# A change to a kernel

A Trainium2 kernel in raw Bass. Each change is traced through the code before it is run; then its result is given, and at the end why.

## The inputs

The reference program's inputs, by name, type and shape:

~~~text
x: float32 [32, 128, 256]
ctx_1024: float32 [32, 128, 256]
L0_xattn_w_q: float32 [256, 256]
L0_xattn_b_q: float32 [256]
L0_xattn_w_k: float32 [256, 256]
L0_xattn_b_k: float32 [256]
L0_xattn_w_v: float32 [256, 256]
L0_xattn_b_v: float32 [256]
L0_xattn_w_o: float32 [256, 256]
L0_xattn_b_o: float32 [256]
L0_ffn_router: float32 [256, 8]
L0_ffn_experts_gate: float32 [8, 256, 128]
L0_ffn_experts_up: float32 [8, 256, 128]
L0_ffn_experts_down: float32 [8, 128, 256]
L0_ffn_shared_gate: float32 [256, 256]
L0_ffn_shared_up: float32 [256, 256]
L0_ffn_shared_down: float32 [256, 256]
L1_xattn_rel_emb: float32 [1024, 16]
L1_xattn_wq: float32 [256, 256]
L1_xattn_bq: float32 [256]
L1_xattn_wk: float32 [256, 256]
L1_xattn_bk: float32 [256]
L1_xattn_wv: float32 [256, 256]
L1_xattn_bv: float32 [256]
L1_xattn_wo: float32 [256, 256]
L1_xattn_bo: float32 [256]
L1_ffn_w1: float32 [1024, 256]
L1_ffn_conv_w: float32 [1024, 1, 3]
L1_ffn_conv_b: float32 [1024]
L1_ffn_w2: float32 [256, 1024]
~~~

## The kernel

This version passes the check below. Parts that the changes do not touch are left out, as marked.

~~~python
import math
from contextlib import ExitStack
import concourse.bass as bass
from concourse import mybir
from concourse.alu_op_type import AluOpType as ALU
F32 = mybir.dt.float32
BF16 = mybir.dt.bfloat16
F16 = mybir.dt.float16
ACT = mybir.ActivationFunctionType
X = mybir.AxisListType.X
P = 128
D = 256
C = D // P
H = 16
DK = D // H
# ... lines 16 to 18 left out
PARTS = 3
# ... lines 20 to 25 stand in the diff
ACT_SCALE = 2.0 ** 10
TAP_SCALE = 2.0 ** 13
LN_EPS = 1e-5
ROUND = 12582912.0
MAXLEN = 512
ATT = ["L0_xattn_w_q", "L0_xattn_w_k", "L0_xattn_w_v", "L0_xattn_w_o",
# ... lines 32 to 45 left out
def at(ap, index):
    return ap[:, bass.ds(index, 1), :].rearrange("p o n -> p (o n)")
def lay_out(nc, ctx, net):
    def sb(name, shape, dt=F32):
        return ctx.enter_context(nc.sbuf_tensor(name, shape, dt))
    net.bank = [ctx.enter_context(nc.psum_tensor(f"bank{i}", [P, 512], F32)) for i in range(8)]
    nb = net.nb
    net.x = sb("x_all", [P, nb, D])
    net.moments = sb("moments_all", [P, nb, 2])
# ... lines 55 to 60 stand in the diff
    net.w_dequant = sb("w_dequant", [P, 2])
    net.conv_w = sb("conv_w", [P, C, 3, 2, HID], F16)
    net.conv_bias = sb("conv_bias", [P, HID], BF16)
    net.half_scale = sb("half_scale", [P, 1])
    net.half_scale_127 = sb("half_scale_127", [P, 1])
    net.rel = sb("rel", [P, 2 * P], BF16)
    net.bias_col = sb("bias_col", [P, C, 4])
    net.bias_row = sb("bias_row", [P, 4, D])
    net.prob_bias = sb("prob_bias", [P, 1])
    net.id_f = sb("id_f", [P, P])
# ... lines 71 to 81 stand in the diff
        w_abs = sb("w_abs", [P, 2])
        w_mean = sb("w_mean", [P, 2])
        w_scale = sb("w_scale", [P, 2])
        rel_raw = sb("rel_raw", [P, 2, DK])
        rel_r1 = sb("rel_r1", [P, 2, DK])
        rel_r2 = sb("rel_r2", [P, 2, DK])
# ... lines 88 to 99 stand in the diff
        consts = sem("consts")
        att_done = sem("att_done")
        att_copied = sem("att_copied")
        abs_done = sem("abs_done")
        mean_done = sem("mean_done")
        dve = sem("dve")
        w12_quantised = sem("w12_quantised")
# ... lines 107 to 110 left out
        bias_ordered = sem("bias_ordered")
# ... lines 112 to 136 stand in the diff
                act.dma_start(rel_raw[:, :, :], ins["L1_xattn_rel_emb"][MAXLEN - P + 1:MAXLEN + P + 1, :]
                              .rearrange("(c p) d -> p c d", p=P)).then_inc(small_loaded, 16)
                for n, name in enumerate(BIASES):
                    act.dma_start(bias_raw[n:n + 1, :], ins[name].rearrange("(a n) -> a n", a=1)).then_inc(small_loaded, 16)
                for n, name in enumerate(ROW_BIASES):
                    act.dma_start(net.bias_row[:, n, :], ins[name].partition_broadcast(P)).then_inc(rows_loaded, 16)
# ... lines 143 to 148 stand in the diff
                    quarter = 0.25 if m in (0, 4) else 1.0
# ... lines 150 to 179 left out
            def _(pool):
                nc.gpsimd.memset(net.id_f[:, :], 0.0).then_inc(zeroed, 1)
                nc.gpsimd.memset(net.id_b[:, :], 0.0).then_inc(zeroed, 1)
                nc.gpsimd.memset(net.pick[:, :, :], 0.0).then_inc(zeroed, 1)
# ... lines 184 to 189 stand in the diff
                for m in (net.id_f, net.id_b):
                    nc.gpsimd.affine_select(out=m[:, :], in_=m[:, :], compare_op=ALU.not_equal, fill=1.0, base=0,
                                            pattern=[[-1, P]], channel_multiplier=1).then_inc(consts, 1)
                for part in range(PARTS):
                    pool.wait_ge(zeroed, 3 + part)
                    nc.gpsimd.affine_select(out=net.pick[:, :, :], in_=net.pick[:, :, :], compare_op=ALU.not_equal,
# ... lines 196 to 208 stand in the diff
                nc.vector.tensor_scalar(w_mean[:, :], net.bank[7][:, 0:2], 1.0 / (HID * D), 1e-5, ALU.mult, ALU.max).then_inc(dve, 1)
                v.wait_ge(dve, 1)
# ... lines 211 to 252 stand in the diff
                        pe.wait_ge(att_copied, m - 3)
                    for c in range(C):
                        for o in range(C):
# ... lines 256 to 263 stand in the diff
                    dst = net.bank[4 + n][:, :].bitcast(BF16)
                    for c in range(HC):
                        if n < 2:
                            src = w_q[:, 0, c * D + n * P:c * D + (n + 1) * P]
# ... lines 268 to 283 left out
def project(nc, net, layer, with_context, ins):
    tag = f"p{layer}"
    pairs = net.nb // 2
# ... lines 287 to 289 left out
    nj = len(jobs)
    values = [(2, 0, net.v_scr[0]), (6, 2, net.v_scr[1])] if with_context else []
    with ExitStack() as ctx:
        def sb(name, shape, dt=F32):
            return ctx.enter_context(nc.sbuf_tensor(f"{tag}_{name}", shape, dt))
        sem = Semaphores(nc, tag)
# ... lines 296 to 299 left out
        parts = [sb(f"parts{j}", [P, 2, PARTS, C * 2 * P], BF16) for j in range(nj)]
        rest = [sb(f"rest{j}", [P, 2, C * 2 * P]) for j in range(nj)]
# ... lines 302 to 311 left out
        part_a = [sem(f"part_a{j}") for j in range(nj)]
        rest1 = [sem(f"rest1_{j}") for j in range(nj)]
        part_b = [sem(f"part_b{j}") for j in range(nj)]
        part_c = [sem(f"part_c{j}") for j in range(nj)]
        val_read = [sem(f"val_read{j}") for j in range(len(values))]
        val_rest = [sem(f"val_rest{j}") for j in range(len(values))]
        val_b = [sem(f"val_b{j}") for j in range(len(values))]
# ... lines 319 to 328 stand in the diff
            def _(sp):
                def load(p, u):
                    sp.dma_start(ctx_in[:, u, :, :], ins["ctx_1024"].rearrange("(n b) p d -> n p b d", b=2)[bass.ds(p, 1)]
                                 .rearrange("n p b d -> p (n b) d")).then_inc(ctx_loaded[u], 16)
                def store(p, u):
                    for j, (_, _, scr, _) in enumerate(jobs):
                        sp.wait_ge(part_c[j], p + 1)
                        sp.wait_ge(part_b[j], p + 1)
                        sp.dma_start(scr.rearrange("n k p t -> n p k t")[bass.ds(p, 1)].rearrange("n p k t -> p (n k) t"),
                                     parts[j][:, u, :, :]).then_inc(stored[u], 16)
# ... lines 339 to 343 left out
                if with_context:
                    load(0, 0)
                    load(1, 1)
# ... lines 347 to 356 stand in the diff
                    for u in range(2):
# ... lines 358 to 361 left out
                for u in range(2):
                    sp.wait_ge(stored[u], per_store * (pairs // 2))
                    if values:
                        sp.wait_ge(val_stored[u], 16 * len(values) * (pairs // 2))
            @block.vector
            def _(v):
                def norm(p, u, first):
                    if not first:
                        v.wait_ge(xT_done, p - 1)
                    for s in range(2):
# ... lines 372 to 380 stand in the diff
                            v.wait_ge(part_c[j], p - 1)
# ... lines 382 to 388 stand in the diff
                        v.wait_ge(val_done[j], p + 1)
                        if not first:
# ... lines 391 to 393 left out
                        nc.vector.tensor_tensor(val[j][:, u, :, :].rearrange("p (b h) w -> p b h w", b=2), product, row,
                                                ALU.add).then_inc(val_read[j], 1)
# ... lines 396 to 414 left out
                    v.wait_ge(ones, 4 * len(values))
# ... lines 416 to 430 stand in the diff
                    for j in range(len(values)):
                        act.wait_ge(val_rest[j], p + 1)
                        nc.scalar.activation(val_parts[j][:, u, :, 1, 0:DK], val[j][:, u, :, :], ACT.Copy).then_inc(val_b[j], 1)
                def work(p, u, first, t):
# ... lines 435 to 437 left out
                    nc.scalar.activation(xT[:, u, :, :].rearrange("p c t -> p (c t)"), bank_x[:, :], ACT.Copy).then_inc(xT_copied, 1)
                    if with_context:
# ... lines 440 to 442 left out
                        nc.scalar.activation(cT[:, u, :, :].rearrange("p c t -> p (c t)"), bank_c[:, :], ACT.Copy).then_inc(cT_copied, 1)
                    if not (isinstance(p, int) and p == 0):
                        value_part_b(p - 1, 1 - u)
                    if not first:
                        act.wait_ge(stored[u], per_store * t)
                    for j, (_, bias, _, order) in enumerate(jobs):
# ... lines 449 to 455 stand in the diff
                    work(u, u, True, 0)
                with act.Fori(1, pairs // 2) as t:
# ... lines 458 to 477 left out
            def _(pe):
# ... lines 479 to 496 left out
                def products(p, u, first):
                    pe.wait_ge(xT_copied, p + 1)
                    for j, (m, _, _, _) in enumerate(jobs):
# ... lines 500 to 510 stand in the diff
                        if not first:
# ... lines 512 to 542 left out
def ge(engine, semaphore, value):
    if not (isinstance(value, int) and value <= 0):
        engine.wait_ge(semaphore, value)
def apart(engine, semaphore, value):
    ge(engine, semaphore, value)
    if not isinstance(value, int):
        engine.nop(nofuse=True)
def attend(nc, net, layer):
    tag = f"a{layer}"
    nb = net.nb
    pos = layer == 1
    m_out = 4 * layer + 3
    with ExitStack() as ctx:
        def sb(name, shape, dt=F32):
            return ctx.enter_context(nc.sbuf_tensor(f"{tag}_{name}", shape, dt))
        sem = Semaphores(nc, tag)
# ... lines 559 to 572 left out
        stats = sb("stats", [P, 6])
        agg = sb("agg", [P, 2])
# ... lines 575 to 587 left out
        shifted = sem("shifted")
# ... lines 589 to 598 left out
        x_biased = sem("x_biased")
# ... lines 600 to 606 stand in the diff
        bank_s = net.bank[0:2]
        bank_t = net.bank[2:4]
        bank_pv = net.bank[4]
# ... lines 610 to 625 left out
        with nc.Block() as block:
# ... lines 627 to 800 left out
            def _(act):
# ... lines 802 to 854 left out
# ... lines 855 to 860 stand in the diff
                    pool.wait_ge(max_done, 4 * k + 4)
                    apart(pool, rows_done, k - 1)
                    nc.gpsimd.tensor_copy(a, neg_max[:, b, :]).then_inc(neg_step, 1)
                    pool.wait_ge(neg_step, 3 * k + 1)
                    nc.gpsimd.tensor_tensor(neg_rest[:, :], neg_max[:, b, :], a, ALU.subtract).then_inc(neg_step, 1)
                    apart(pool, neg_step, 3 * k + 2)
                    nc.gpsimd.tensor_copy(bb, neg_rest[:, :]).then_inc(neg_step, 1)
                    pool.wait_ge(neg_step, 3 * k + 3)
# ... lines 869 to 874 stand in the diff
                        nc.gpsimd.tensor_tensor(x_bias[:, u % 2, :], at(net.x, n), net.bias_row[:, 2 * layer + 1, :], ALU.add).then_inc(x_biased, 1)
                    for q in range(QUADS):
                        if do_s and q == (3 if pos else 2):
                            negative_parts(k, u)
# ... lines 879 to 887 stand in the diff
                    return ap[:, 4 * q:4 * q + 4, :]
                def maximum(k, u, q):
# ... lines 890 to 893 left out
                    nc.vector.tensor_reduce(neg_max[:, u % 2, 4 * q:4 * q + 4], src, X, ALU.max, negate=True).then_inc(max_done, 1)
# ... lines 895 to 922 left out
                def moments(n):
                    apart(v, ln, 2 * n + 1)
                    nc.vector.bn_aggr(agg[:, :], stats[:, :]).then_inc(ln, 1)
# ... lines 926 to 928 left out
                def slot(k, u, t):
# ... lines 930 to 962 left out
                    else:
# ... lines 964 to 978 left out
                        if do_o:
                            moments(n)
# ... lines 981 to 988 stand in the diff
    with ExitStack() as ctx:
        def sb(name, shape, dt=F32):
# ... lines 991 to 1009 stand in the diff
# ... lines 1010 to 1027 left out
        left = sb("left", [P, 16])
# ... lines 1029 to 1035 stand in the diff
        tap_scaled = sem("tap_scaled")
# ... lines 1037 to 1041 left out
        scaling = sem("scaling")
        largest_turned = sem("largest_turned")
        largest_spread = sem("largest_spread")
        w_high = sem("w_high")
        w_low = sem("w_low")
# ... lines 1047 to 1055 left out
        down_done = sem("down_done")
# ... lines 1057 to 1063 stand in the diff
        bank_g = [net.bank[1], net.bank[3], net.bank[1]]
        bank_u = [net.bank[2], net.bank[4], net.bank[1]]
# ... lines 1066 to 1074 stand in the diff
            with engine.Fori(1, nb // 2 - 1) as t:
# ... lines 1076 to 1079 left out
        def active(k):
            static = isinstance(k, int)
            return not static or k < nb, not static or k >= 1, not static or k < nb - 1
# ... lines 1083 to 1101 stand in the diff
                def turn(k, u):
# ... lines 1103 to 1107 left out
                def route_logits(k, u):
                    pe.wait_ge(xT_copied, k + 1)
                    for c in range(C):
# ... lines 1111 to 1124 stand in the diff
                    pe.wait_ge(acts_ready, 3 * k + n + 1)
                    ge(pe, actsT_copied, 3 * k + n - (0 if n == 0 else 1))
                    for e in range(lo, hi):
                        i = nc.tensor.transpose(bank_a[n % 2][:, (e - lo) * P:(e - lo + 1) * P], acts[:, e, :], net.id_f[:, :])
                    i.then_inc(actsT_done, 1)
                def sum_down(k, n):
                    lo, hi = UNITS[n]
# ... lines 1132 to 1134 left out
                    for e in range(lo, hi):
                        i = nc.tensor.matmul(bank_o[:, 0:D], actsT[:, e, :], down[:, e, :], start=(e == 0), stop=(e == NC - 1))
                    i.then_inc(down_done, 1)
                def slot(k, u):
# ... lines 1139 to 1146 stand in the diff
                        sum_down(k - 1, 1)
                        sum_down(k - 1, 2)
                    if units:
# ... lines 1150 to 1154 left out
                        sum_down(k, 0)
# ... lines 1156 to 1167 stand in the diff
            def _(act):
                def copy_x(k, u):
                    act.wait_ge(xT_done, k + 1)
                    ge(act, unit_done, 3 * k - 3)
                    nc.scalar.activation(x_parts[:, u, 0, :, :].rearrange("p c t -> p (c t)"), bank_x[:, 0:D], ACT.Copy,
                                         scale=ACT_SCALE).then_inc(x_high, 1)
                    nc.scalar.activation(xT[:, u, :, :].rearrange("p c t -> p (c t)"), bank_x[:, 0:D], ACT.Copy).then_inc(xT_copied, 1)
                def route_exp(k):
                    act.wait_ge(route, 9 * k + 2)
                    nc.scalar.activation(expd[:, :], logits, ACT.Exp, bias=neg_top[:, :], accum_out=exp_sum[:, :]).then_inc(exp_ready, 1)
# ... lines 1178 to 1188 left out
                def slot(k, u):
                    units, end, after = active(k)
# ... lines 1191 to 1194 left out
                    if units:
# ... lines 1196 to 1200 left out
                        copy_acts(k, 1)
# ... lines 1202 to 1212 stand in the diff
                def subtract(out, in0, in1):
                    nc.gpsimd.tensor_tensor(out, in0, in1, ALU.subtract).then_inc(tap_work, 1)
# ... lines 1215 to 1217 left out
                nc.gpsimd.tensor_scalar(flat, flat, tap_scale[:, 0:1], None, ALU.mult).then_inc(tap_work, 1)
                nc.gpsimd.tensor_scalar(bias_all[:, :], bias_all[:, :], tap_scale[:, 1:2], None, ALU.mult).then_inc(tap_work, 1)
# ... lines 1220 to 1234 left out
                for part, values in enumerate((taps_high, taps_low)):
                    for c in range(C):
# ... lines 1237 to 1245 stand in the diff
                    ge(v, xT_done, k - 1)
                    nc.vector.tensor_scalar(normed[:, u, :], at(net.x, k), at(net.moments[:, :, 0:1], k), at(net.rstd, k),
                                            ALU.subtract, ALU.mult).then_inc(normed_ready, 1)
# ... lines 1249 to 1302 left out
                def slot(k, u):
# ... lines 1304 to 1314 left out
                    if after:
                        lower_x(k + 1, 1 - u)
                        route_begin(k + 1)
# ... lines 1318 to 1344 stand in the diff
                                            apply_absolute_value=True).then_inc(tap_scaled, 1)
                    v.wait_ge(tap_scaled, 1)
                    nc.vector.tensor_scalar(tap_step[:, 1:2], tap_step[:, 0:1], 1e-6, 1.0 / TAP_SCALE, ALU.max, ALU.mult).then_inc(tap_scaled, 1)
                    v.wait_ge(tap_scaled, 2)
                    nc.vector.reciprocal(tap_scale[:, 0:1], tap_step[:, 1:2]).then_inc(tap_scaled, 1)
                    nc.vector.tensor_scalar(tap_step[:, 2:3], tap_step[:, 1:2], net.w_dequant[:, 0:1], 1.0 / ACT_SCALE, ALU.mult, ALU.mult).then_inc(tap_scaled, 1)
                    v.wait_ge(tap_scaled, 4)
                    nc.vector.reciprocal(tap_scale[:, 1:2], tap_step[:, 2:3]).then_inc(tap_scaled, 1)
                    nc.vector.tensor_scalar(net.half_scale[:, :], tap_step[:, 2:3], 0.5, None, ALU.mult).then_inc(tap_scaled, 1)
# ... lines 1354 to 1356 left out
                v.wait_ge(filled, 2)
# ... lines 1358 to 1370 stand in the diff
    with ExitStack() as ctx:
        def sb(name, shape, dt=F32):
            return ctx.enter_context(nc.sbuf_tensor(f"f_{name}", shape, dt))
        sem = Semaphores(nc, "f")
# ... lines 1375 to 1417 left out
        bank_o = net.bank[6]
# ... lines 1419 to 1603 left out
def build(nc, ins, out):
    net = Net()
    net.nb = ins["x"].shape[0]
    pairs = net.nb // 2
    net.q_scr = [nc.dram_tensor(f"q_scratch{n}", (pairs, PARTS, P, C * 2 * P), BF16, kind="Internal").ap() for n in range(2)]
    net.k_scr = [nc.dram_tensor(f"k_scratch{n}", (pairs, PARTS, P, C * 2 * P), BF16, kind="Internal").ap() for n in range(2)]
# ... lines 1610 to 1619 stand in the diff
def kernel(**inputs):
# ... lines 1621 to 1625 left out
    arrays, ins = {}, {}
    for name, value in inputs.items():
        a = _np.ascontiguousarray(value)
        arrays[f"in_{name}_dram"] = a
        ins[name] = nc.dram_tensor(f"in_{name}_dram", a.shape, _mybir.dt.from_np(a.dtype), kind="ExternalInput").ap()
    shape = inputs["x"].shape
# ... lines 1632 to 1634 left out
~~~

## The check

Each version is built for the chip and then run in the instruction-level simulator with its race detector on. The run must end, and the outputs must be finite and agree with the reference within bounds. A version can fail by a data race, a semaphore race, a deadlock, NaN or inf, wrong values, a read of memory that it has not written, or a refusal by the build. The simulator fills memory that was never written with NaN and refuses most reads of bytes that still belong to an earlier tile.

## Change 1, to the kernel above

~~~diff
--- before.py
+++ after.py
@@ -20,6 +20,7 @@
 ROWS = 6 * DK
 NE = 8
 DE = 128
+PIECES = 10
 HID = 1024
 HC = HID // P
 HALF = HID // 2
@@ -55,6 +56,7 @@
     net.var_eps = sb("var_eps_all", [P, nb, 1])
     net.rstd = sb("rstd_all", [P, nb, 1])
     net.minus_half = sb("minus_half", [P, nb, 1])
+    net.eps = sb("eps", [P, 1])
     net.wT = sb("wT", [P, 8, C, D])
     net.w1T = sb("w1T", [P, C, HID], BF16)
     net.w2T = sb("w2T", [P, HC, D], BF16)
@@ -71,11 +73,38 @@
     net.id_b = sb("id_b", [P, P], BF16)
     net.ones_b = sb("ones_b", [P, P], BF16)
     net.pick = sb("pick", [PARTS * H, H, P], BF16)
+def lay_out_experts(nc, ctx, net):
+    def sb(name, shape, dt=F32):
+        return ctx.enter_context(nc.sbuf_tensor(name, shape, dt))
+    net.w_pieces = sb("w_pieces", [P, PIECES, 512])
+    net.down = sb("down", [P, NE + C, D])
+    net.router = sb("router", [P, C, NE])
+    net.piece_max = sb("piece_max", [P, net.nb // 2, 1])
+    net.moe_loaded = nc.alloc_semaphore("moe_loaded")
+    net.ups_loaded = nc.alloc_semaphore("ups_loaded")
+def load_experts(engine, net, ins):
+    for n in range(PIECES):
+        c = n % 2
+        s = slice(c * P, (c + 1) * P)
+        piece = net.w_pieces[:, n, :]
+        if n < 8:
+            name = ("L0_ffn_experts_gate", "L0_ffn_experts_up")[n // 2 % 2]
+            lo = 4 * (n // 4)
+            engine.dma_start(piece.rearrange("p (e d) -> p e d", e=4), ins[name][lo:lo + 4, s, :].rearrange("e p d -> p e d")).then_inc(net.ups_loaded, 16)
+        else:
+            engine.dma_start(piece[:, 0:D], ins["L0_ffn_shared_gate"][s, :]).then_inc(net.ups_loaded, 16)
+            engine.dma_start(piece[:, D:2 * D], ins["L0_ffn_shared_up"][s, :]).then_inc(net.ups_loaded, 16)
+    engine.dma_start(net.router[:, :, :], ins["L0_ffn_router"].rearrange("(c p) e -> p c e", p=P)).then_inc(net.moe_loaded, 16)
+    for c in range(C):
+        engine.dma_start(net.down[:, NE + c, :], ins["L0_ffn_shared_down"][c * P:(c + 1) * P, :]).then_inc(net.moe_loaded, 16)
+    engine.dma_start(net.down[:, 0:NE, :], ins["L0_ffn_experts_down"].rearrange("e p d -> p e d")).then_inc(net.moe_loaded, 16)
 def prepare(nc, net, ins):
     with ExitStack() as ctx:
         def sb(name, shape, dt=F32):
             return ctx.enter_context(nc.sbuf_tensor(name, shape, dt))
         sem = Semaphores(nc, "w")
+        nb = net.nb
+        quarters = [slice(n * nb // 4, (n + 1) * nb // 4) for n in range(4)]
         raw = sb("raw_att", [P, 8, C, D])
         w_raw = sb("w_raw", [P, 2, 2048])
         w_q = sb("w_q", [P, 2, 2048], BF16)
@@ -88,12 +117,11 @@
         rel_parts = sb("rel_parts", [P, 2, 6, DK], BF16)
         bias_raw = sb("bias_raw", [4, D])
         bias_apart = sb("bias_apart", [4, C, P])
-        stats = sb("stats0", [P, 4, 6])
+        stats = sb("stats0", [P, nb // 4, 6])
         ones_f = sb("ones_f", [P, P])
-        agg = sb("agg0", [P, 4, 2])
         att_loaded = sem("att_loaded")
         w12_loaded = sem("w12_loaded")
-        x_loaded = sem("x_loaded")
+        x_loaded = [sem(f"x_loaded{n}") for n in range(4)]
         small_loaded = sem("small_loaded")
         rows_loaded = sem("rows_loaded")
         zeroed = sem("zeroed")
@@ -112,25 +140,24 @@
         bias_done = sem("bias_done")
         small_copied = sem("small_copied")
         ln_stats = sem("ln_stats")
-        ln_aggregated = sem("ln_aggregated")
         ln = sem("ln")
         var_ready = sem("var_ready")
-        nb = net.nb
+        shifted = sem("shifted")
         with nc.Block() as block:
             @block.sync
             def _(sp):
-                for m in range(8):
-                    sp.dma_start(raw[:, m, :, :], ins[ATT[m]].rearrange("(c p) i -> p c i", p=P)).then_inc(att_loaded, 16)
                 sp.dma_start(w_raw[:, 0, :].rearrange("p (c i) -> p c i", c=HC),
                              ins["L1_ffn_w1"].rearrange("(c p) i -> p c i", p=P)).then_inc(w12_loaded, 16)
                 sp.dma_start(w_raw[:, 1, :].rearrange("p (c i) -> p c i", c=C),
                              ins["L1_ffn_w2"].rearrange("(c p) i -> p c i", p=P)).then_inc(w12_loaded, 16)
+                for n, s in enumerate(quarters):
+                    sp.dma_start(net.x[:, s, :], ins["x"][s].rearrange("b p d -> p b d")).then_inc(x_loaded[n], 16)
+                for m in range(8):
+                    sp.dma_start(raw[:, m, :, :], ins[ATT[m]].rearrange("(c p) i -> p c i", p=P)).then_inc(att_loaded, 16)
+                load_experts(sp, net, ins)
+                sp.wait_ge(att_loaded, 128)
                 for n in range(4):
-                    s = slice(n * nb // 4, (n + 1) * nb // 4)
-                    sp.dma_start(net.x[:, s, :], ins["x"][s].rearrange("b p d -> p b d")).then_inc(x_loaded, 16)
-                for s in (att_loaded,):
-                    sp.wait_ge(s, 128)
-                sp.wait_ge(x_loaded, 64)
+                    sp.wait_ge(x_loaded[n], 16)
                 sp.wait_ge(w12_loaded, 32)
             @block.scalar
             def _(act):
@@ -143,6 +170,9 @@
                 act.wait_ge(small_loaded, 80)
                 nc.scalar.activation(bias_apart[:, :, :].rearrange("n o (d h) -> n o d h", d=DK),
                                      bias_raw[:, :].rearrange("n (h o d) -> n o d h", o=C, d=DK), ACT.Copy).then_inc(bias_ordered, 1)
+                act.wait_ge(dve, 2)
+                for n in range(2):
+                    nc.scalar.activation(w_raw[:, n, :], w_raw[:, n, :], ACT.Copy, bias=ROUND, scale=w_scale[:, n:n + 1]).then_inc(shifted, 1)
                 for m in range(8):
                     act.wait_ge(att_done, m + 1)
                     src = net.bank[m % 4][:, :]
@@ -184,6 +214,7 @@
                 nc.gpsimd.memset(ones_f[:, :], 1.0).then_inc(consts, 1)
                 nc.gpsimd.memset(net.ones_b[:, :], 1.0).then_inc(consts, 1)
                 nc.gpsimd.memset(net.conv_bias[:, :], 0.0).then_inc(consts, 1)
+                nc.gpsimd.memset(net.eps[:, :], LN_EPS).then_inc(consts, 1)
                 nc.gpsimd.memset(net.minus_half[:, :, :], -0.5).then_inc(consts, 1)
                 nc.gpsimd.memset(net.prob_bias[:, :], math.log(2.0 ** 13)).then_inc(consts, 1)
                 pool.wait_ge(zeroed, 3)
@@ -196,13 +227,23 @@
                                             fill=1.0, base=-part * H, pattern=[[-1, H], [0, P]],
                                             channel_multiplier=1).then_inc(zeroed, 1)
                 pool.wait_ge(zeroed, 6)
-                pool.wait_ge(var_ready, 1)
-                pool.wait_ge(consts, 7)
-                nc.gpsimd.tensor_tensor(net.rstd[:, :, 0], net.var_eps[:, :, 0], net.minus_half[:, :, 0], ALU.pow).then_inc(consts, 1)
                 pool.wait_ge(consts, 8)
+                for n, s in enumerate(quarters):
+                    pool.wait_ge(var_ready, n + 1)
+                    nc.gpsimd.tensor_tensor(net.rstd[:, s, 0], net.var_eps[:, s, 0], net.minus_half[:, s, 0], ALU.pow).then_inc(consts, 1)
+                pool.wait_ge(consts, 12)
             @block.vector
             def _(v):
-                step = 0
+                def moments(n):
+                    s = quarters[n]
+                    v.wait_ge(x_loaded[n], 16)
+                    for b in range(s.start, s.stop):
+                        nc.vector.bn_stats(stats[:, b - s.start, :], net.x[:, b, :]).then_inc(ln_stats, 1)
+                    for b in range(s.start, s.stop):
+                        v.wait_ge(ln_stats, b + 1)
+                        nc.vector.bn_aggr(net.moments[:, b, :], stats[:, b - s.start, :]).then_inc(ln, 1)
+                    v.wait_ge(ln, s.stop)
+                    nc.vector.tensor_scalar(net.var_eps[:, s, 0], net.moments[:, s, 1], LN_EPS, None, ALU.add).then_inc(var_ready, 1)
                 v.wait_ge(w12_loaded, 32)
                 nc.vector.tensor_reduce(w_abs[:, :], w_raw[:, :, :], X, ALU.add, apply_absolute_value=True).then_inc(abs_done, 1)
                 v.wait_ge(mean_done, 1)
@@ -211,42 +252,35 @@
                 nc.vector.reciprocal(w_scale[:, :], w_mean[:, :]).then_inc(dve, 1)
                 v.wait_ge(dve, 2)
                 nc.vector.reciprocal(net.w_dequant[:, :], w_scale[:, :]).then_inc(dve, 1)
+                moments(0)
                 for n in range(2):
-                    nc.vector.tensor_scalar(w_raw[:, n, :], w_raw[:, n, :], w_scale[:, n:n + 1], 1.0, ALU.mult, ALU.min).then_inc(dve, 1)
-                    v.wait_ge(dve, 4 + 2 * n)
-                    nc.vector.tensor_scalar(w_raw[:, n, :], w_raw[:, n, :], -1.0, ROUND, ALU.max, ALU.add).then_inc(dve, 1)
-                    v.wait_ge(dve, 5 + 2 * n)
-                    nc.vector.tensor_scalar(w_q[:, n, :], w_raw[:, n, :], -ROUND, None, ALU.add).then_inc(w12_quantised, 1)
-                v.wait_ge(dve, 7)
+                    v.wait_ge(shifted, n + 1)
+                    nc.vector.tensor_scalar(w_raw[:, n, :], w_raw[:, n, :], -ROUND, 1.0, ALU.add, ALU.min).then_inc(dve, 1)
+                    v.wait_ge(dve, 4 + n)
+                    nc.vector.tensor_scalar(w_q[:, n, :], w_raw[:, n, :], -1.0, None, ALU.max).then_inc(w12_quantised, 1)
+                moments(1)
                 v.wait_ge(small_loaded, 80)
                 ra, rb, rc = (rel_parts[:, :, n, :] for n in (2, 1, 0))
                 nc.vector.tensor_copy(ra, rel_raw[:, :, :]).then_inc(dve, 1)
+                v.wait_ge(dve, 6)
+                nc.vector.tensor_tensor(rel_r1[:, :, :], rel_raw[:, :, :], ra, ALU.subtract).then_inc(dve, 1)
+                v.wait_ge(dve, 7)
+                nc.vector.tensor_copy(rb, rel_r1[:, :, :]).then_inc(dve, 1)
                 v.wait_ge(dve, 8)
-                nc.vector.tensor_tensor(rel_r1[:, :, :], rel_raw[:, :, :], ra, ALU.subtract).then_inc(dve, 1)
+                nc.vector.tensor_tensor(rel_r2[:, :, :], rel_r1[:, :, :], rb, ALU.subtract).then_inc(dve, 1)
                 v.wait_ge(dve, 9)
-                nc.vector.tensor_copy(rb, rel_r1[:, :, :]).then_inc(dve, 1)
-                v.wait_ge(dve, 10)
-                nc.vector.tensor_tensor(rel_r2[:, :, :], rel_r1[:, :, :], rb, ALU.subtract).then_inc(dve, 1)
-                v.wait_ge(dve, 11)
                 nc.vector.tensor_copy(rc, rel_r2[:, :, :]).then_inc(rel_ready, 1)
                 nc.vector.tensor_copy(rel_parts[:, :, 3, :], rb).then_inc(rel_ready, 1)
                 nc.vector.tensor_copy(rel_parts[:, :, 4, :], ra).then_inc(rel_ready, 1)
                 nc.vector.tensor_copy(rel_parts[:, :, 5, :], ra).then_inc(rel_ready, 1)
-                v.wait_ge(x_loaded, 64)
-                with v.Fori(0, nb // 4) as t:
-                    for i in range(4):
-                        nc.vector.bn_stats(stats[:, i, :], at(net.x, 4 * t + i)).then_inc(ln_stats, 1)
-                    for i in range(4):
-                        apart(v, ln_stats, 4 * t + i + 1)
-                        nc.vector.bn_aggr(agg[:, i, :], stats[:, i, :]).then_inc(ln_aggregated, 1)
-                    v.wait_ge(ln_aggregated, 4 * t + 4)
-                    nc.vector.tensor_copy(net.moments[:, bass.ds(4 * t, 4), :], agg[:, :, :]).then_inc(ln, 1)
-                v.wait_ge(ln, nb // 4)
-                nc.vector.tensor_scalar(net.var_eps[:, :, 0], net.moments[:, :, 1], LN_EPS, None, ALU.add).then_inc(var_ready, 1)
-                v.wait_ge(var_ready, 1)
+                moments(2)
+                moments(3)
+                v.wait_ge(var_ready, 4)
             @block.tensor
             def _(pe):
-                pe.wait_ge(consts, 7)
+                pe.wait_ge(consts, 8)
+                pe.wait_ge(abs_done, 1)
+                nc.tensor.matmul(net.bank[7][:, 0:2], ones_f[:, :], w_abs[:, :], start=True, stop=True).then_inc(mean_done, 1)
                 pe.wait_ge(att_loaded, 128)
                 for m in range(8):
                     if m >= 4:
@@ -256,8 +290,6 @@
                             i = nc.tensor.transpose(net.bank[m % 4][:, (c * C + o) * P:(c * C + o + 1) * P],
                                                     raw[:, m, o, c * P:(c + 1) * P], net.id_f[:, :])
                     i.then_inc(att_done, 1)
-                pe.wait_ge(abs_done, 1)
-                nc.tensor.matmul(net.bank[7][:, 0:2], ones_f[:, :], w_abs[:, :], start=True, stop=True).then_inc(mean_done, 1)
                 pe.wait_ge(w12_quantised, 2)
                 pe.wait_ge(dve, 1)
                 for n in range(4):
@@ -319,10 +351,12 @@
         val_c = [sem(f"val_c{j}") for j in range(len(values))]
         val_stored = [sem(f"val_stored{i}") for i in range(2)]
         ones = sem("ones")
+        slices = sem("slices")
         stored = [sem(f"stored{i}") for i in range(2)]
         per_store = 16 * nj
         bank_x, bank_c = net.bank[0], net.bank[1]
-        bank_j = net.bank[2:2 + nj]
+        both = not with_context
+        bank_j = [[net.bank[2 + j], net.bank[3 if both else 2 + j]] for j in range(nj)]
         bank_v = net.bank[5:7]
         with nc.Block() as block:
             @block.sync
@@ -347,10 +381,10 @@
                 def work(p, u):
                     if not (isinstance(p, int) and p == 0):
                         store_values(p - 1, 1 - u)
-                    store(p, u)
                     if with_context and not (isinstance(p, int) and p >= pairs - 2):
                         sp.wait_ge(cT_done, p + 1)
                         load(p + 2, u)
+                    store(p, u)
                 for u in range(2):
                     work(u, u)
                 with sp.Fori(1, pairs // 2 - 1) as t:
@@ -372,9 +406,17 @@
                         i = nc.vector.tensor_scalar(normed[:, u, s, :], at(net.x, 2 * p + s), at(net.moments[:, :, 0:1], 2 * p + s),
                                                     at(net.rstd, 2 * p + s), ALU.subtract, ALU.mult)
                     i.then_inc(normed_ready, 1)
+                def largest(p):
+                    if isinstance(p, int) and p == 0:
+                        v.wait_ge(net.ups_loaded, 16 * (PIECES + C))
+                    width = PIECES * 512 // pairs
+                    every = net.w_pieces[:, :, :].rearrange("p n w -> p (n w)").rearrange("p (n w) -> p n w", w=width)
+                    nc.vector.tensor_reduce(at(net.piece_max, p), at(every, p), X, ALU.max, apply_absolute_value=True).then_inc(slices, 1)
                 def work(p, u, first, t):
                     if not (isinstance(p, int) and p == 0):
                         value_part_c(p - 1, 1 - u)
+                    if with_context:
+                        largest(p)
                     for j, (_, bias, _, _) in enumerate(jobs):
                         v.wait_ge(part_a[j], p + 1)
                         if not first:
@@ -382,7 +424,7 @@
                         for o in range(C):
                             s = slice(o * 2 * P, (o + 1) * 2 * P)
                             i = nc.vector.scalar_tensor_tensor(
-                                out=rest[j][:, u, s], in0=bank_j[j][:, s], scalar=net.bias_col[:, o, bias:bias + 1],
+                                out=rest[j][:, u, s], in0=bank_j[j][u][:, s], scalar=net.bias_col[:, o, bias:bias + 1],
                                 in1=parts[j][:, u, jobs[j][3].index(0), s], op0=ALU.add, op1=ALU.subtract)
                         i.then_inc(rest1[j], 1)
                     for j, (_, bias, _) in enumerate(values):
@@ -416,15 +458,17 @@
                 norm(0, 0, True)
                 norm(1, 1, True)
                 for u in range(2):
+                    norm(2 + u, u, False)
                     work(u, u, True, 0)
-                    norm(2 + u, u, False)
                 with v.Fori(1, pairs // 2 - 1) as t:
                     for u in range(2):
+                        norm(2 * t + u + 2, u, False)
                         work(2 * t + u, u, False, t)
-                        norm(2 * t + u + 2, u, False)
                 for u in range(2):
                     work(pairs - 2 + u, u, False, pairs // 2 - 1)
                 value_part_c(pairs - 1, 1)
+                if with_context:
+                    v.wait_ge(slices, pairs)
             @block.scalar
             def _(act):
                 def value_part_b(p, u):
@@ -449,7 +493,7 @@
                         act.wait_ge(proj_done[j], p + 1)
                         for o in range(C):
                             s = slice(o * 2 * P, (o + 1) * 2 * P)
-                            i = nc.scalar.activation(parts[j][:, u, order.index(0), s], bank_j[j][:, s], ACT.Identity,
+                            i = nc.scalar.activation(parts[j][:, u, order.index(0), s], bank_j[j][u][:, s], ACT.Identity,
                                                      bias=net.bias_col[:, o, bias:bias + 1])
                         i.then_inc(part_a[j], 1)
                 for u in range(2):
@@ -500,11 +544,10 @@
                         src = xT if j == 0 else cT
                         if j == 1:
                             pe.wait_ge(cT_copied, p + 1)
-                        if not first:
-                            pe.wait_ge(rest1[j], p)
+                        ge(pe, rest1[j], p - both)
                         for o in range(C):
                             for c in range(C):
-                                i = nc.tensor.matmul(bank_j[j][:, o * 2 * P:(o + 1) * 2 * P], net.wT[:, m, c, o * P:(o + 1) * P],
+                                i = nc.tensor.matmul(bank_j[j][u][:, o * 2 * P:(o + 1) * 2 * P], net.wT[:, m, c, o * P:(o + 1) * P],
                                                      src[:, u, c, :], start=(c == 0), stop=(c == C - 1))
                         i.then_inc(proj_done[j], 1)
                     for j, (m, _, _) in enumerate(values):
@@ -600,7 +643,6 @@
         x_added = sem("x_added")
         ln = sem("ln")
         stats_ready = sem("stats_ready")
-        var_ready = sem("var_ready")
         final = sem("final")
         pos_done = sem("pos_done")
         pos_copied = sem("pos_copied")
@@ -855,6 +897,11 @@
                 pipeline(act, nb, slot)
             @block.gpsimd
             def _(pool):
+                def deviation(n):
+                    pool.wait_ge(stats_ready, n + 1)
+                    nc.gpsimd.tensor_tensor(at(net.var_eps, n), at(net.moments[:, :, 1:2], n), net.eps[:, :], ALU.add).then_inc(final, 1)
+                    pool.wait_ge(final, 2 * n + 1)
+                    nc.gpsimd.tensor_tensor(at(net.rstd, n), at(net.var_eps, n), net.minus_half[:, 0, :], ALU.pow).then_inc(final, 1)
                 def negative_parts(k, u):
                     b = u % 2
                     a, bb, c = (neg_parts[:, b, n, :] for n in range(PARTS))
@@ -869,6 +916,8 @@
                     nc.gpsimd.tensor_tensor(c, neg_rest[:, :], bb, ALU.subtract).then_inc(neg_ready, 1)
                 def slot(k, u, t):
                     do_s, do_e, do_o = active(k, u, t)
+                    if not isinstance(k, int) or k >= 3:
+                        deviation(k - 3)
                     if do_o:
                         n = k - 2
                         ge(pool, x_added, n - 1)
@@ -879,9 +928,8 @@
                         if do_e and LOW[q] == "pool":
                             make_low(nc.gpsimd, pool, k - 1, u, q)
                 pipeline(pool, nb, slot)
-                pool.wait_ge(var_ready, 1)
-                nc.gpsimd.tensor_tensor(net.rstd[:, :, 0], net.var_eps[:, :, 0], net.minus_half[:, :, 0], ALU.pow).then_inc(final, 1)
-                pool.wait_ge(final, 1)
+                deviation(nb - 1)
+                pool.wait_ge(final, 2 * nb)
             @block.vector
             def _(v):
                 def quad(ap, q):
@@ -981,8 +1029,6 @@
                             keep_moments(n)
                 pipeline(v, nb, slot)
                 v.wait_ge(stats_ready, nb)
-                nc.vector.tensor_scalar(net.var_eps[:, :, 0], net.moments[:, :, 1], LN_EPS, None, ALU.add).then_inc(var_ready, 1)
-                v.wait_ge(var_ready, 1)
         sem.release()
 def experts(nc, net, ins):
     nb = net.nb
@@ -991,19 +1037,13 @@
             return ctx.enter_context(nc.sbuf_tensor(f"m_{name}", shape, dt))
         sem = Semaphores(nc, "m")
         NC = NE + C
-        gate = sb("gate", [P, C, NE, DE])
-        up = sb("up", [P, C, NE, DE])
-        shared = sb("shared", [P, C, 2, D])
-        gate_parts = sb("gate_parts", [P, C, 2, NE, DE], F16)
-        up_parts = sb("up_parts", [P, C, 2, NE, DE], F16)
-        shared_parts = sb("shared_parts", [P, C, 2, 2, D], F16)
-        largest = sb("largest", [P, 4])
+        w_parts = sb("w_parts", [P, 2, PIECES, 512], F16)
+        largest = sb("largest", [P, 1])
         largest_row = sb("largest_row", [1, 1])
         ones_row = sb("ones_row", [1, P])
         w_scale = sb("w_scale", [P, 1])
         w_step = sb("w_step", [P, 5])
-        down = sb("down", [P, NC, D])
-        router = sb("router", [P, C, NE])
+        down, router = net.down, net.router
         normed = sb("normed", [P, 2, D])
         xT = sb("xT", [P, 2, C, P])
         x_parts = sb("x_parts", [P, 2, 2, C, P], F16)
@@ -1029,7 +1069,6 @@
         coef = sb("coef", [P, 2, NE])
         stats = sb("stats", [P, 6])
         agg = sb("agg", [P, 2])
-        loaded = sem("loaded")
         filled = sem("filled")
         normed_ready = sem("normed_ready")
         taps_loaded = sem("taps_loaded")
@@ -1057,7 +1096,6 @@
         x_added = sem("x_added")
         ln = sem("ln")
         stats_ready = sem("stats_ready")
-        var_ready = sem("var_ready")
         final = sem("final")
         bank_x = net.bank[0]
         logits = bank_x[:, D:D + NE]
@@ -1066,9 +1104,6 @@
         bank_a = net.bank[5:7]
         bank_o = net.bank[7]
         UNITS = ((0, 4), (4, 8), (8, 10))
-        PIECES = [(w[:, c, lo:hi, :], w_parts[:, c, :, lo:hi, :]) for lo, hi in UNITS[:2]
-                  for w, w_parts in ((gate, gate_parts), (up, up_parts)) for c in range(C)]
-        PIECES += [(shared[:, c, :, :], shared_parts[:, c, :, :, :]) for c in range(C)]
         def steps(engine, slot):
             for k in range(2):
                 slot(k, k % 2)
@@ -1083,19 +1118,9 @@
         with nc.Block() as block:
             @block.sync
             def _(sp):
-                sp.dma_start(router[:, :, :], ins["L0_ffn_router"].rearrange("(c p) e -> p c e", p=P)).then_inc(loaded, 16)
-                for c in range(C):
-                    s = slice(c * P, (c + 1) * P)
-                    sp.dma_start(gate[:, c, :, :], ins["L0_ffn_experts_gate"][:, s, :].rearrange("e p d -> p e d")).then_inc(loaded, 16)
-                    sp.dma_start(up[:, c, :, :], ins["L0_ffn_experts_up"][:, s, :].rearrange("e p d -> p e d")).then_inc(loaded, 16)
-                    sp.dma_start(shared[:, c, 0, :], ins["L0_ffn_shared_gate"][s, :]).then_inc(loaded, 16)
-                    sp.dma_start(shared[:, c, 1, :], ins["L0_ffn_shared_up"][s, :]).then_inc(loaded, 16)
-                    sp.dma_start(down[:, NE + c, :], ins["L0_ffn_shared_down"][s, :]).then_inc(loaded, 16)
-                sp.dma_start(down[:, 0:NE, :], ins["L0_ffn_experts_down"].rearrange("e p d -> p e d")).then_inc(loaded, 16)
                 sp.dma_start(taps[:, :, :].rearrange("p c k -> p (c k)"),
                              ins["L1_ffn_conv_w"].rearrange("c o k -> (c o k)").partition_broadcast(P)).then_inc(taps_loaded, 16)
                 sp.dma_start(bias_all[:, :], ins["L1_ffn_conv_b"].partition_broadcast(P)).then_inc(taps_loaded, 16)
-                sp.wait_ge(loaded, 192)
                 sp.wait_ge(taps_loaded, 32)
             @block.tensor
             def _(pe):
@@ -1111,14 +1136,14 @@
                         i = nc.tensor.matmul(logits, xT[:, u, c, :], router[:, c, :], start=(c == 0), stop=(c == C - 1))
                     i.then_inc(logits_done, 1)
                 def unit(k, u, n):
-                    lo, hi = UNITS[n]
+                    if isinstance(k, int) and k == 0:
+                        pe.wait_ge(w_low, (4, 8, PIECES)[n])
                     ge(pe, acts_ready, (3 * k, 3 * k - 1, 3 * k + 1)[n])
-                    for w, bank in (((gate_parts, bank_g[n]), (up_parts, bank_u[n])) if n < 2 else ((shared_parts, bank_g[n]),)):
+                    for m, bank in enumerate((bank_g[n], bank_u[n]) if n < 2 else (bank_g[n],)):
                         terms = [(c, a, b) for c in range(C) for a, b in ((0, 0), (0, 1), (1, 0))]
-                        for m, (c, a, b) in enumerate(terms):
-                            rhs = w[:, c, b, lo:hi, :] if n < 2 else w[:, c, b, :, :]
-                            i = nc.tensor.matmul(bank[:, :], x_parts[:, u, a, c, :], rhs.rearrange("p e d -> p (e d)"),
-                                                 start=(m == 0), stop=(m == len(terms) - 1))
+                        for j, (c, a, b) in enumerate(terms):
+                            i = nc.tensor.matmul(bank[:, :], x_parts[:, u, a, c, :], w_parts[:, b, 4 * n + 2 * m + c, :],
+                                                 start=(j == 0), stop=(j == len(terms) - 1))
                     i.then_inc(unit_done, 1)
                 def turn_acts(k, n):
                     lo, hi = UNITS[n]
@@ -1139,8 +1164,6 @@
                     units, end, after = active(k)
                     if units:
                         pe.wait_ge(x_low, k + 1)
-                        if isinstance(k, int) and k == 0:
-                            pe.wait_ge(w_low, len(PIECES))
                         unit(k, u, 0)
                     if end:
                         turn_acts(k - 1, 2)
@@ -1156,12 +1179,12 @@
                         turn_acts(k, 1)
                         if after:
                             route_logits(k + 1, 1 - u)
-                pe.wait_ge(scaling, 5)
-                nc.tensor.transpose(bank_o[0:1, 0:P], largest[:, 3:4], net.id_f[:, :]).then_inc(largest_turned, 1)
-                pe.wait_ge(scaling, 6)
+                pe.wait_ge(scaling, 2)
+                nc.tensor.transpose(bank_o[0:1, 0:P], largest[:, :], net.id_f[:, :]).then_inc(largest_turned, 1)
+                pe.wait_ge(scaling, 3)
                 nc.tensor.matmul(bank_o[:, 0:1], ones_row[:, :], largest_row[:, :], start=True, stop=True).then_inc(largest_spread, 1)
                 turn(0, 0)
-                pe.wait_ge(loaded, 192)
+                pe.wait_ge(net.moe_loaded, 64)
                 route_logits(0, 0)
                 steps(pe, slot)
             @block.scalar
@@ -1202,11 +1225,11 @@
                         if after:
                             route_exp(k + 1)
                 copy_x(0, 0)
+                act.wait_ge(scaling, 5)
+                for n in range(PIECES):
+                    nc.scalar.activation(w_parts[:, 0, n, :], net.w_pieces[:, n, :], ACT.Copy, scale=w_scale[:, :]).then_inc(w_high, 1)
+                route_exp(0)
                 act.wait_ge(scaling, 8)
-                for w, parts in PIECES:
-                    nc.scalar.activation(parts[:, 0, :, :], w, ACT.Copy, scale=w_scale[:, :]).then_inc(w_high, 1)
-                route_exp(0)
-                act.wait_ge(scaling, 11)
                 steps(act, slot)
             @block.gpsimd
             def _(pool):
@@ -1237,9 +1260,12 @@
                         for tap in range(3):
                             nc.gpsimd.tensor_tensor(net.conv_w[:, c, tap, part, :], net.w1T[:, c, :], values[:, :, tap], ALU.mult).then_inc(tap_work, 1)
                 pool.wait_ge(tap_work, 8 + PARTS + 6 * C)
-                pool.wait_ge(var_ready, 1)
-                nc.gpsimd.tensor_tensor(net.rstd[:, :, 0], net.var_eps[:, :, 0], net.minus_half[:, :, 0], ALU.pow).then_inc(final, 1)
-                pool.wait_ge(final, 1)
+                with pool.Fori(0, nb) as k:
+                    pool.wait_ge(stats_ready, k + 1)
+                    nc.gpsimd.tensor_tensor(at(net.var_eps, k), at(net.moments[:, :, 1:2], k), net.eps[:, :], ALU.add).then_inc(final, 1)
+                    pool.wait_ge(final, 2 * k + 1)
+                    nc.gpsimd.tensor_tensor(at(net.rstd, k), at(net.var_eps, k), net.minus_half[:, 0, :], ALU.pow).then_inc(final, 1)
+                pool.wait_ge(final, 2 * nb)
             @block.vector
             def _(v):
                 def norm(k, u):
@@ -1318,27 +1344,23 @@
                         route_end(k + 1, 1 - u)
                 def scale_weights():
                     nc.vector.memset(ones_row[:, :], 1.0).then_inc(scaling, 1)
-                    v.wait_ge(loaded, 192)
-                    for n, w in enumerate((gate, up, shared)):
-                        nc.vector.tensor_reduce(largest[:, n:n + 1], w[:, :, :, :].rearrange("p c e d -> p (c e d)"), X, ALU.max,
-                                                apply_absolute_value=True).then_inc(scaling, 1)
-                    v.wait_ge(scaling, 4)
-                    nc.vector.tensor_reduce(largest[:, 3:4], largest[:, 0:3], X, ALU.max).then_inc(scaling, 1)
+                    nc.vector.tensor_reduce(largest[:, :], net.piece_max[:, :, 0], X, ALU.max).then_inc(scaling, 1)
                     v.wait_ge(largest_turned, 1)
                     nc.vector.tensor_reduce(largest_row[:, :], bank_o[0:1, 0:P], X, ALU.max).then_inc(scaling, 1)
                     v.wait_ge(largest_spread, 1)
                     nc.vector.tensor_scalar(w_step[:, 0:1], bank_o[:, 0:1], 1e-6, 1.0 / TAP_SCALE, ALU.max, ALU.mult).then_inc(scaling, 1)
-                    v.wait_ge(scaling, 7)
+                    v.wait_ge(scaling, 4)
                     nc.vector.reciprocal(w_scale[:, :], w_step[:, 0:1]).then_inc(scaling, 1)
                     nc.vector.tensor_scalar(w_step[:, 1:2], w_step[:, 0:1], 1.0 / ACT_SCALE, None, ALU.mult).then_inc(scaling, 1)
-                    v.wait_ge(scaling, 9)
+                    v.wait_ge(scaling, 6)
                     nc.vector.tensor_scalar(w_step[:, 3:4], w_step[:, 1:2], 0.5, None, ALU.mult).then_inc(scaling, 1)
                     nc.vector.tensor_scalar(w_step[:, 4:5], w_step[:, 1:2], w_step[:, 1:2], 0.5, ALU.mult, ALU.mult).then_inc(scaling, 1)
-                    v.wait_ge(scaling, 11)
-                    for n, (w, parts) in enumerate(PIECES):
+                    v.wait_ge(scaling, 8)
+                def lower_weights(first, end):
+                    for n in range(first, end):
                         v.wait_ge(w_high, n + 1)
-                        nc.vector.scalar_tensor_tensor(out=parts[:, 1, :, :], in0=w, scalar=w_scale[:, :], in1=parts[:, 0, :, :],
-                                                       op0=ALU.mult, op1=ALU.subtract).then_inc(w_low, 1)
+                        nc.vector.scalar_tensor_tensor(out=w_parts[:, 1, n, :], in0=net.w_pieces[:, n, :], scalar=w_scale[:, :],
+                                                       in1=w_parts[:, 0, n, :], op0=ALU.mult, op1=ALU.subtract).then_inc(w_low, 1)
                 def scale_taps():
                     v.wait_ge(taps_loaded, 32)
                     nc.vector.tensor_reduce(tap_step[:, 0:1], taps[:, :, :].rearrange("p c k -> p (c k)"), X, ALU.max,
@@ -1358,13 +1380,13 @@
                 norm(0, 0)
                 scale_weights()
                 lower_x(0, 0)
+                lower_weights(0, 4)
                 route_begin(0)
                 route_end(0, 0)
+                lower_weights(4, PIECES)
                 scale_taps()
                 steps(v, slot)
                 v.wait_ge(stats_ready, nb)
-                nc.vector.tensor_scalar(net.var_eps[:, :, 0], net.moments[:, :, 1], LN_EPS, None, ALU.add).then_inc(var_ready, 1)
-                v.wait_ge(var_ready, 1)
         sem.release()
 def bitnet(nc, net, out):
     nb = net.nb
@@ -1610,10 +1632,12 @@
     net.v_scr = [nc.dram_tensor(f"v_scratch{n}", (pairs, P, 2 * H * PARTS * VW), BF16, kind="Internal").ap() for n in range(2)]
     with ExitStack() as ctx:
         lay_out(nc, ctx, net)
-        prepare(nc, net, ins)
-        project(nc, net, 0, True, ins)
-        attend(nc, net, 0)
-        experts(nc, net, ins)
+        with ExitStack() as experts_ctx:
+            lay_out_experts(nc, experts_ctx, net)
+            prepare(nc, net, ins)
+            project(nc, net, 0, True, ins)
+            attend(nc, net, 0)
+            experts(nc, net, ins)
         project(nc, net, 1, False, ins)
         attend(nc, net, 1)
         bitnet(nc, net, out)
~~~

### Trace

**1. Hunks in order.**
- Constants and `lay_out`: `PIECES = 10`, `net.eps`.
- `lay_out_experts` / `load_experts`: `w_pieces`, `down`, `router`, `piece_max`, semaphores `moe_loaded` and `ups_loaded`.
- `prepare`: `x_loaded` becomes four semaphores, `agg` goes, DMA order changes, ACT does the rounding shift (`shifted`), `consts` gains one memset, statistics run by quarter, the mean matmul moves first.
- `project`: banks `bank_j[j][u]`, load before store, `largest`, `norm` ahead of `work`.
- `attend`: `deviation` on Pool, `var_ready` gone.
- `experts`: `w_parts`, renumbered `scaling`, split `lower_weights`, Pool loop for `rstd`.
- `build`: `experts_ctx` around the first four phases.

**2. Load counts.** Pieces 0 to 7 are one DMA each, and pieces 8 and 9 are two each: 12 DMAs, 192. The reader waits `16 * (PIECES + C)` = 16·12 = 192. `moe_loaded`: router 1, shared down 2, experts down 1, total 64; PE waits 64. Both waits ask for the full total, so shared semaphores with out-of-order DMA completion are harmless. The Trainium skill's DMA page says only the full increment means that the data has landed, and that is what is asked.

**3. Piece layout.** n=0,1 gate c=0,1 for experts 0-3; n=2,3 up; n=4,5 gate for 4-7; n=6,7 up; n=8,9 shared `[gate | up]`. `unit` reads `4 * n + 2 * m + c`: n=0 gives 0,1 then 2,3; n=1 gives 4..7; n=2 gives 8,9. 4·128 = 512 columns fill one bank. The mapping matches the old operands.

**4. `consts`.** The printed memsets are ones_f, ones_b, conv_bias, eps, minus_half, prob_bias = 6, plus two `affine_select` = 8. PE and Pool wait 8. Four `rstd` quarters make 12, waited at the end. `ones_f` and `eps` are covered.

**5. Rounding on two engines.** Does ACT overwrite `w_raw` before the absolute sum has read it? ACT waits `dve` 2, which follows `mean_done`, which follows `abs_done`. `dve` 2 is the reciprocal that writes `w_scale`. DVE then waits `shifted` n+1; its in-place op gives `dve` 4, then 5, and the waits are `4 + n`. Rel parts: copy gives 6, wait 6; 7, 7; 8, 8; 9, 9. Round then clip equals clip then round for integer bounds ±1. `ACT.Copy` with immediate bias and a `[P,1]` scale is an affine form the engine computes.

**6. Cycle in `prepare`?** PE: consts, abs, mean matmul, then the attention transposes. ACT: bias order, `dve` 2, shifts, then copies. DVE needs `mean_done`, then `x_loaded[0]`, then `shifted`. None waits on a later item of another. Bank 7 is rewritten by the w transposes only after `dve` 1, when DVE has read it.

**7. Quarter statistics.** With quarter size nb/4, `bn_stats` b increments to b+1, `bn_aggr` waits b+1, and `ln` reaches `s.stop` before `var_eps` and before the next quarter reuses `stats`. Pool waits `var_ready` n+1. SP waits each `x_loaded[n]`. Ordered.

**8. DMAs outstanding over the end of `prepare`.** Their targets live in `experts_ctx`, which closes after `experts`. DVE waits 192 in `project` at p=0, and PE waits 64 in `experts`, so both finish before the space is reused.

**9. `largest`.** Width is 5120/pairs, for example 320 at 16 pairs. Column p of `piece_max` is written once per trip, for p=0, a middle p and pairs-1; `slices` reaches pairs and is waited. The reduce in `experts` reads every column. nb is 32 by the shape of `x`, so pairs is 16, which divides 5120.

**10. `norm` ahead of `work`: a deadlock?** norm(2,0) waits `xT_done` 1: only turn 0. norm(3,1) waits 2: turn 1 needs the ACT copy of xT 0, which is done because DVE's work(0) waited on `part_a`. Middle: norm(p+2) waits turn p, which needs ACT's first copy in work(p-1); DVE has finished work(p-1), so ACT is past it. Last norm is pairs-1. The context for turn p was loaded in SP work(p-2), whose waits lie on DVE work already complete. No cycle.

**11. SP order.** `load(p + 2, u)` waits `cT_done` p+1, so the transposes have read `ctx_in[:, u]`. That turn does not wait for `store(p)`; ACT's `stored[u]` wait concerns p-2. Closed.

**12. Banks of `bank_j`.** With context there is one bank per job and `rest1[j] ≥ p`: p=0 skips, p=1 waits 1. Without context `cT` is not filled and j=0 uses banks 2 and 3, waiting p-1: p=2 waits 1, meaning bank 2 of p=0 was read by DVE, after its `part_a` wait. No bank is written again before its readers are done. The job list is left out; j=1 reads `cT`, which points to one job.

**13. `deviation`.** Before n, `final` is 2n; the add makes 2n+1, waited; the pow makes 2n+2. Slots k≥3 give n=0..nb-2, then nb-1 follows; the end waits 2·nb. Moments n=k-3 are kept in DVE's slot k-1, so the `stats_ready` wait in Pool's slot k is on an earlier slot. Does the dynamic loop start at k≥3? `pipeline` is left out. A start at k=2 would make index -1. `u % 2` suggests a period longer than two, but that stays unseen.

**14. Pool loop in `experts`.** It writes `rstd` k after `stats_ready` k+1. DVE's norm(k) lies far earlier in the chain that produces those statistics. `minus_half[:, 0, :]` and `eps` are `[P,1]` SBUF operands, legal for Pool.

**15. `scaling`.** memset 1, reduce 2, row 3, step0 4, reciprocal 5, step1 6, step3 7, step4 8. PE waits 2 and 3; DVE 4, 6, 8; ACT 5 for `w_scale`, 8 before steps. All match.

**16. `lower_weights` split.** ACT's ten high parts need no DVE step after 5. DVE takes 0-3, routes (`exp_ready` follows the ten), then 4-9. PE waits 4, 8, 10 at k=0, which is static. Each piece is ready before its matmul.

**17. Space.** `w_pieces` 20480 B, `down` 10240, `router` 64, now also live in `attend`. Most of `attend`'s buffers are left out, so no total can be formed.

**18. Weighing.** No printed line yields a fault. Unseen risks are the start of `pipeline` and room in `attend`. The riskiest new access is the cross-phase read of `w_pieces`, closed by `v.wait_ge(net.ups_loaded, 16 * (PIECES + C))`. The forecast is that it passes.

Verdict before the run: it passes the check (chance of passing: 77 in 100).

### Result

The version passed the check.

## Why change 1 passed

A near version deadlocked:

~~~text
DeadlockException: Deadlock detected!
simulate(): machine quiescent with 68 timeline(s) still parked — deadlock:
  core 0 I-102: parked on SemWait { wait: SyncWait { sync_type: semaphore, id: 116, ant_name: Some("w_dve"), wait_mode: sem_ge_imm, wait_value: Some(2), wait_reg: None }, receive_overhead_ns: 8 }
  core 0 I-177: parked on SemWait { wait: SyncWait { sync_type: semaphore, id: 127, ant_name: Some("w_var_ready"), wait_mode: sem_ge_imm, wait_value: Some(1), wait_reg: None }, receive_overhead_ns: 35 }
[cut]
~~~

From that version to this one:

~~~diff
--- before.py
+++ after.py
@@ -280,4 +280,6 @@
             def _(pe):
                 pe.wait_ge(consts, 8)
+                pe.wait_ge(abs_done, 1)
+                nc.tensor.matmul(net.bank[7][:, 0:2], ones_f[:, :], w_abs[:, :], start=True, stop=True).then_inc(mean_done, 1)
                 pe.wait_ge(att_loaded, 128)
                 for m in range(8):
@@ -289,6 +291,4 @@
                                                     raw[:, m, o, c * P:(c + 1) * P], net.id_f[:, :])
                     i.then_inc(att_done, 1)
-                pe.wait_ge(abs_done, 1)
-                nc.tensor.matmul(net.bank[7][:, 0:2], ones_f[:, :], w_abs[:, :], start=True, stop=True).then_inc(mean_done, 1)
                 pe.wait_ge(w12_quantised, 2)
                 pe.wait_ge(dve, 1)
~~~

The easiest place to break is the new ring of waits in `prepare`. ACT now issues `act.wait_ge(dve, 2)` before its shifts, and so before every attention copy that raises `att_copied`. `dve` reaches 2 only after DVE passes `v.wait_ge(mean_done, 1)`, and PE's matmul raises `mean_done`. That matmul must therefore not sit behind any PE wait that needs an ACT copy.

This version places `pe.wait_ge(abs_done, 1)` and the matmul ahead of the transpose loop. PE then needs only `consts` and the absolute sum, and neither depends on ACT.

The near version left both lines after the loop. At m = 4, PE stopped at `pe.wait_ge(att_copied, m - 3)`, value 1, while ACT waited for `dve` 2 and DVE for `mean_done` 1: a three-engine cycle. The message shows I-102 parked on `w_dve` ≥ 2, likely ACT. I-177, parked on `w_var_ready` ≥ 1, is likely Pool, because `moments(0)` stands behind the stalled DVE waits. PE's and DVE's own entries are not in the printed part.

In the kernel before the change the matmul also followed the loop, but ACT had no `dve` wait before its copies, so no ring existed.

The rule comes from the code and message: each engine runs its own stream in order, and a wait blocks all that follows it.

On a chip. No chip run of this version is shown, and a pass in the simulator leaves that open.

The trace in hindsight. The forecast was right. Step 6 decided it: it places the mean matmul before the transposes and ACT's `dve` 2 before the copies, though it does not name the `att_copied` wait at m = 4.

One clause is false, in step 10: "whose waits lie on DVE work already complete". The wait directly before `load(p + 2, u)` is `sp.wait_ge(cT_done, p + 1)`, raised by PE; for the load of p it asks for p - 1.

The other counts hold: 192, 64, `consts` 8 and 12, `dve` 9, `scaling` 8, `final` 2·nb.

Steps 12, 13 and 17 rested on the left-out jobs, `pipeline` and `attend` buffers. The pass settles these for the tested shapes.

To carry over. When a change puts a new wait ahead of copies that free PSUM banks on one engine, follow that wait back through each engine to its producer, and check that the producer does not stand behind a wait for those same copies.
